# Attention, then a gated leaky-memory cell, output projection and layer normalisation

A Trainium2 kernel in raw Bass, and a series of changes to it. Each change is traced through the code, then its result is given.

The kernel walks over pairs of batch rows in a software pipeline: step `s` runs attention and gating for pair `s + 1` (flag `a`), the decaying-memory sums for pair `s` (flag `r`) and output and normalisation for pair `s - 1` (flag `z`). PE writes its products into two two-bank PSUM buffers `work[0]` and `work[1]` and, for the near sums, into `nearP`; ACT and DVE evacuate them. The near sums run as sixteen products in twelve groups; DVE places product 0 in `acc` and the rest in the four slots of `prod`, and Pool adds those into `acc`. SP loads and stores through single or parity buffers. Hand-written semaphores, whose counts in the loop are computed from `s`, order everything across engines, while order within an engine follows its queue or an explicit wait.

## The kernel

This version passes the check below.

~~~python
from contextlib import ExitStack
import concourse.bass as bass
from concourse import mybir
F32 = mybir.dt.float32
F32R = mybir.dt.float32r
I32 = mybir.dt.int32
ALU = mybir.AluOpType
ACT = mybir.ActivationFunctionType
AX_X = mybir.AxisListType.X
P = 128
def build(nc, x_pos, f_pos, x_chn, f_chn, stage, tau, wn2T, bn2, blendT, embed, tau_ctx, wgT, bg, wn1T, bn1, wsT, bs,
          wtT, bt, woT, gamma, beta, out):
    PAIRS, _, NB, ST, D = x_pos.shape
    _, _, CT, _, S = x_chn.shape
    B = PAIRS * NB
    NT = blendT.shape[1]
    NH = wn1T.shape[1]
    NSTAGE = embed.shape[0]
    CH = 16
    REP = P // NT
    KT = S // (REP * CH)
    N = NB * S
    CHN = N // CH
    EPS = 1e-5
    HC = CH // 2
    GROUPS = [(j,) for j in range(HC)] + [(j, j + 1) for j in range(HC, CH, 2)]
    NG = len(GROUPS)
    def width(j):
        return max((CH - j + 1) // 2 * 2, HC)
    NPROD = 4
    NADD = CH - 1
    FAR_AFTER = 9
    bias_d = nc.dram_tensor("bias_rows", (PAIRS, NB, S), F32, kind="Internal").ap()
    with ExitStack() as ctx:
        def sb(name, shape, dt=F32):
            return ctx.enter_context(nc.sbuf_tensor(name, shape, dt))
        def sem(name):
            return ctx.enter_context(nc.semaphore(name))
        ident = sb("ident", [P, P])
        zeros = sb("zeros", [P, S])
        WgT = sb("WgT", [P, 2 * CT, D])
        Wn1T = sb("Wn1T", [P, CT, P])
        Wn2T = sb("Wn2T", [P, REP, NT])
        WsT = sb("WsT", [P, CT, D])
        WtT = sb("WtT", [P, CT, D])
        WoT = sb("WoT", [P, CT, D])
        gammaB = sb("gammaB", [P, D])
        betaB = sb("betaB", [P, D])
        bgC = sb("bgC", [P, CT])
        bsC = sb("bsC", [P, CT])
        btC = sb("btC", [P, CT])
        bn1C = sb("bn1C", [P, 1])
        bn2C = sb("bn2C", [P, 1])
        tauC = sb("tauC", [P, 1])
        alphaC = sb("alphaC", [P, 1])
        tauX = sb("tauX", [P, 1])
        alphaX = sb("alphaX", [P, 1])
        decayX = sb("decayX", [P, S])
        blT = sb("blT", [P, CT, NT])
        blM = sb("blM", [P, CT])
        blS = sb("blS", [P, CT])
        blR = sb("blR", [P, CT])
        w4 = sb("w4", [P, CT, REP, NT])
        wrep = sb("wrep", [P, D])
        powers = sb("powers", [P, S + 1])
        chunkend = sb("chunkend", [P, P])
        leave = sb("leave", [P, P // CH, NT])
        read = sb("read", [P, KT, S])
        near = sb("near", [P, CH, D], F32R)
        stI = sb("stI", [NSTAGE, B], I32)
        stF = sb("stF", [NSTAGE, B])
        rowI = sb("rowI", [NSTAGE, 1], I32)
        rowF = sb("rowF", [NSTAGE, 1])
        hot = sb("hot", [NSTAGE, B])
        emb = sb("emb", [NSTAGE, S])
        biasR = sb("biasR", [B, S])
        Wgh, Wgl = sb("Wgh", [P, CT, D], F32R), sb("Wgl", [P, CT, D], F32R)
        Wn1h, Wn1l = sb("Wn1h", [P, CT, P], F32R), sb("Wn1l", [P, CT, P], F32R)
        Wsh, Wsl = sb("Wsh", [P, CT, D], F32R), sb("Wsl", [P, CT, D], F32R)
        negHalf = sb("negHalf", [P, NB * ST])
        xn = sb("xn", [P, NB, ST, D])
        kn = sb("kn", [P, NB, ST, D])
        xT = sb("xT", [P, CT, NB, S])
        kT = sb("kT", [P, CT, NB, S])
        bias = sb("bias", [P, NB, S])
        qT = sb("qT", [P, CT, NB, S])
        prob = sb("prob", [P, NB, ST, S])
        probT = sb("probT", [P, ST, NB, S])
        rowmax = sb("rowmax", [P, NB, ST])
        negmax = sb("negmax", [P, NB, ST])
        rowsum = sb("rowsum", [P, NB, ST])
        rowinv = sb("rowinv", [P, NB, ST])
        x2n = sb("x2n", [P, NB, ST, D])
        x2b = sb("x2b", [P, 2, NB, ST, D])
        x2T = sb("x2T", [P, CT, NB, S])
        x2h, x2l = sb("x2h", [P, CT, NB, S], F32R), sb("x2l", [P, CT, NB, S], F32R)
        cxT = sb("cxT", [P, CT, NB, S])
        h1 = sb("h1", [P, N])
        thM = sb("thM", [P, N])
        mN = sb("mN", [P, NB * ST, NT])
        ms = sb("ms", [P, 2, N], F32R)
        thG = sb("thG", [P, CT, N])
        gT = sb("gT", [P, 2, CT, N])
        gn = sb("gn", [P, NB, ST, D])
        lv = sb("lv", [P, NB * ST, P // CH, NT])
        Hw = sb("Hw", [P, NB, KT, D])
        prod = sb("prod", [P, NPROD, CT, N])
        farT = sb("farT", [P, CT, N])
        acc = sb("acc", [P, 2, CT, N])
        soma = sb("soma", [P, 2, CT, N])
        thT = sb("thT", [P, CT, N])
        sgT = sb("sgT", [P, CT, N])
        stats = sb("stats", [P, NB * ST, 6])
        both = sb("both", [P, NB * ST, 2])
        dif = sb("dif", [P, NB * ST])
        dif2 = sb("dif2", [P, NB * ST])
        mean = sb("mean", [P, NB * ST])
        varE = sb("varE", [P, NB * ST])
        rstd = sb("rstd", [P, NB * ST])
        cen = sb("cen", [P, NB * ST, D])
        y = sb("y", [P, 2, NB, ST, D])
        wide = prod[:, :, :, :].rearrange("p i t n -> p (i t n)").rearrange("p (j d) -> p j d", d=D)
        assert NPROD * CT * N == CH * D and CH % NPROD == 0
        nearP = [ctx.enter_context(nc.psum_tensor(f"nearP{i}", [P, CT, N], F32)) for i in range(2)]
        work = [ctx.enter_context(nc.psum_tensor(f"work{i}", [P, 2, N], F32)) for i in range(2)]
        w_in = sem("w_in")
        bias_out = sem("bias_out")
        x_in = sem("x_in")
        k_in = sem("k_in")
        xT_in = sem("xT_in")
        kT_in = sem("kT_in")
        bias_in = sem("bias_in")
        y_out = [sem(f"y_out{i}") for i in range(2)]
        w_late = sem("w_late")
        c_zero = sem("c_zero")
        c_ident, c_row, c_mask = sem("c_ident"), sem("c_row"), sem("c_mask")
        c_exp, c_blexp = sem("c_exp"), sem("c_blexp")
        c_bias_ps, c_wrep_ps, c_leave_ps = sem("c_bias_ps"), sem("c_wrep_ps"), sem("c_leave_ps")
        c_hot, c_blmax, c_w4 = sem("c_hot"), sem("c_blmax"), sem("c_w4")
        c_biasrow = sem("c_biasrow")
        c_chunkend, c_leave, c_const = sem("c_chunkend"), sem("c_leave"), sem("c_const")
        c_dve = sem("c_dve")
        q_pool = sem("q_pool")
        score_ps = sem("score_ps")
        max_dv, negmax_dv = sem("max_dv"), sem("negmax_dv")
        prob_sb = sem("prob_sb")
        rowinv_dv = sem("rowinv_dv")
        pT_ps, pT_sb = sem("pT_ps"), sem("pT_sb")
        att_ps = sem("att_ps")
        x2_dv = sem("x2_dv")
        x2b_pool = sem("x2b_pool")
        x2T_ps, x2T_sb = sem("x2T_ps"), sem("x2T_sb")
        x2l_dv = sem("x2l_dv")
        cx_dv = sem("cx_dv")
        h1_ps, h1_sb = sem("h1_ps"), sem("h1_sb")
        g_ps, thG_sb, g_dv = sem("g_ps"), sem("thG_sb"), sem("g_dv")
        m_ps, thM_sb, ms_dv = sem("m_ps"), sem("thM_sb"), sem("ms_dv")
        mN_ps, mN_sb = sem("mN_ps"), sem("mN_sb")
        lv_pool = sem("lv_pool")
        gn_ps, gn_sb = sem("gn_ps"), sem("gn_sb")
        st_ps, Hw_dv = sem("st_ps"), sem("Hw_dv")
        far_ps, far_sb = sem("far_ps"), sem("far_sb")
        near_ps, near_dv, near_pool = sem("near_ps"), sem("near_dv"), sem("near_pool")
        far_pool = sem("far_pool")
        soma_ps, soma_sb = sem("soma_ps"), sem("soma_sb")
        tg_ps, tg_sb, sg_dv = sem("tg_ps"), sem("tg_sb"), sem("sg_dv")
        o_ps, o_sb = sem("o_ps"), sem("o_sb")
        st_dv, both_dv, mean_dv, var_dv = sem("st_dv"), sem("both_dv"), sem("mean_dv"), sem("var_dv")
        rstd_pool = sem("rstd_pool")
        cen_dv, y_dv = sem("cen_dv"), sem("y_dv")
        NLOAD = 13 + 2 * REP
        NLATE = 2 + REP
        NZERO = 7
        def need(eng, s, value):
            if not isinstance(value, int) or value > 0:
                eng.wait_ge(s, value)
        def steps(eng, body):
            def peeled(s):
                body(s, s + 2 < PAIRS, s + 1 < PAIRS, 0 <= s < PAIRS, s >= 1, (s + 1) % 2, (s + 1) // 2)
            peeled(-1)
            peeled(0)
            with eng.Fori(0, (PAIRS - 4) // 2) as i:
                body(i * 2 + 1, True, True, True, True, 0, i + 1)
                body(i * 2 + 2, True, True, True, True, 1, i + 1)
            for s in range(PAIRS - 3, PAIRS + 1):
                peeled(s)
        block = ctx.enter_context(nc.Block())
        @block.sync
        def _(sp):
            def load_xT(pair):
                sp.dma_start(xT[:, :, :, :], x_chn[pair]).then_inc(xT_in, 16)
            def load_bias(pair):
                sp.dma_start(bias[:, :, :], bias_d[pair].partition_broadcast(P)).then_inc(bias_in, 16)
            def load_kT(pair):
                sp.dma_start(kT[:, :, :, :], f_chn[pair]).then_inc(kT_in, 16)
            def load_kn(pair):
                sp.dma_start(kn[:, :, :, :], f_pos[pair]).then_inc(k_in, 16)
            def load_xn(pair):
                sp.dma_start(xn[:, :, :, :], x_pos[pair]).then_inc(x_in, 16)
            load_xT(0)
            load_kT(0)
            loads = [
                (stI[:, :], stage.partition_broadcast(NSTAGE)), (emb[:, :], embed),
                (tauX[:, :], tau_ctx.partition_broadcast(P)),
                (blT[:, :, :], blendT.rearrange("(t p) n -> p t n", p=P)),
                (WgT[:, :, :], wgT.rearrange("(t p) n -> p t n", p=P)),
                (WsT[:, :, :], wsT.rearrange("(t p) n -> p t n", p=P)),
                (WtT[:, :, :], wtT.rearrange("(t p) n -> p t n", p=P)),
                (WoT[:, :, :], woT.rearrange("(t p) n -> p t n", p=P)),
                (gammaB[:, :], gamma.partition_broadcast(P)), (betaB[:, :], beta.partition_broadcast(P)),
                (bgC[:, :], bg), (bsC[:, :], bs), (btC[:, :], bt),
            ]
            for dst, src in loads:
                sp.dma_start(dst, src).then_inc(w_in, 16)
            for r in range(REP):
                sp.dma_start(tauC[r * NT:(r + 1) * NT, :], tau.rearrange("(n o) -> n o", o=1)).then_inc(w_in, 16)
                sp.dma_start(bn2C[r * NT:(r + 1) * NT, :], bn2.rearrange("(n o) -> n o", o=1)).then_inc(w_in, 16)
            assert len(loads) + 2 * REP == NLOAD
            sp.wait_ge(c_zero, NZERO)
            sp.dma_start(Wn1T[:, :, 0:NH], wn1T.rearrange("(t p) n -> p t n", p=P)).then_inc(w_late, 16)
            sp.dma_start(bn1C[0:NH, :], bn1.rearrange("(n o) -> n o", o=1)).then_inc(w_late, 16)
            for r in range(REP):
                sp.dma_start(Wn2T[0:NH, r, :], wn2T).then_inc(w_late, 16)
            load_kn(0)
            load_xn(0)
            sp.wait_ge(c_biasrow, 1)
            sp.dma_start(bias_d.rearrange("q b s -> (q b) s"), biasR[:, :]).then_inc(bias_out, 16)
            sp.wait_ge(bias_out, 16)
            load_bias(0)
            def load_next(s):
                need(sp, q_pool, s + 2)
                load_xT(s + 2)
                load_bias(s + 2)
                need(sp, score_ps, (s + 2) * 2)
                load_kT(s + 2)
                need(sp, att_ps, (s + 2) * 2)
                load_kn(s + 2)
                need(sp, x2_dv, (s + 2) * 4)
                load_xn(s + 2)
            def store_last(s, par):
                need(sp, y_dv, s * 4)
                sp.dma_start(out[s - 1], y[:, par]).then_inc(y_out[par], 16)
            load_next(-1)
            load_next(0)
            with sp.Fori(0, (PAIRS - 4) // 2) as i:
                for u in range(2):
                    load_next(i * 2 + 1 + u)
                    store_last(i * 2 + 1 + u, u)
            load_next(PAIRS - 3)
            for s in range(PAIRS - 3, PAIRS + 1):
                store_last(s, (s + 1) % 2)
            for par in range(2):
                sp.wait_ge(y_out[par], 16 * (PAIRS // 2 + 1))
        @block.gpsimd
        def _(pool):
            pool.memset(ident[:, :], 0.0).then_inc(c_zero, 1)
            pool.memset(zeros[:, :], 0.0).then_inc(c_zero, 1)
            pool.memset(Wn1T[:, :, :], 0.0).then_inc(c_zero, 1)
            pool.memset(Wn2T[:, :, :], 0.0).then_inc(c_zero, 1)
            pool.memset(bn1C[:, :], 0.0).then_inc(c_zero, 1)
            pool.memset(read[:, :, :], 0.0).then_inc(c_zero, 1)
            pool.memset(negHalf[:, :], -0.5).then_inc(c_zero, 1)
            pool.wait_ge(c_zero, NZERO)
            pool.affine_select(out=ident[:, :], in_=ident[:, :], compare_op=ALU.not_equal, fill=1.0, base=0,
                               pattern=[[-1, P]], channel_multiplier=1).then_inc(c_ident, 1)
            pool.iota(rowI[:, :], pattern=[[0, 1]], base=0, channel_multiplier=1).then_inc(c_row, 1)
            pool.wait_ge(c_leave, 1)
            pool.affine_select(out=leave[:, :, :], in_=leave[:, :, :], compare_op=ALU.is_ge, fill=0.0, base=0,
                               pattern=[[-CH, P // CH], [0, NT]], channel_multiplier=1).then_inc(c_mask, 1)
            pool.wait_ge(c_mask, 1)
            pool.affine_select(out=leave[:, :, :], in_=leave[:, :, :], compare_op=ALU.is_ge, fill=0.0,
                               base=CH - 1, pattern=[[CH, P // CH], [0, NT]],
                               channel_multiplier=-1).then_inc(c_mask, 1)
            pool.wait_ge(c_mask, 2)
            pool.wait_ge(w_in, 16 * NLOAD)
            def queries(pair):
                need(pool, xT_in, (pair + 1) * 16)
                need(pool, bias_in, (pair + 1) * 16)
                need(pool, score_ps, pair * 2)
                pool.tensor_tensor(qT[:, :, :, :], xT[:, :, :, :],
                                   bias[:, :, :].unsqueeze(1).to_broadcast([P, CT, NB, S]),
                                   ALU.add).then_inc(q_pool, 1)
            queries(0)
            def body(s, n, a, r, z, pa, h):
                pr = 1 - pa
                def add(j):
                    if not r:
                        return
                    need(pool, near_dv, s * CH + j + 1)
                    if j == FAR_AFTER + 1:
                        need(pool, far_pool, s + 1)
                    elif j > 1:
                        need(pool, near_pool, s * NADD + j - 1)
                    d = acc[:, pr].rearrange("p t (c k) -> p t c k", k=CH)[:, :, :, j:CH]
                    src = prod[:, j % NPROD, :, 0:CHN * (CH - j)].rearrange("p t (c k) -> p t c k", k=CH - j)
                    pool.tensor_tensor(d, d, src, ALU.add).then_inc(near_pool, 1)
                    if j == FAR_AFTER:
                        need(pool, far_sb, (s + 1) * 2)
                        need(pool, near_pool, s * NADD + j)
                        pool.tensor_tensor(acc[:, pr], acc[:, pr], farT[:, :, :], ALU.add)\
                            .then_inc(far_pool, 1)
                for j in range(1, 5):
                    add(j)
                if n:
                    queries(s + 2)
                for j in range(5, 8):
                    add(j)
                if z:
                    tail(s)
                for j in range(8, 10):
                    add(j)
                if a:
                    need(pool, x2_dv, (s + 2) * 4)
                    if z:
                        need(pool, y_dv, s * 4)
                    bb = betaB[:, :].unsqueeze(1).to_broadcast([P, NB * ST, D])
                    pool.tensor_tensor(x2b[:, pa].rearrange("p b t d -> p (b t) d"),
                                       x2n[:, :, :, :].rearrange("p b t d -> p (b t) d"), bb,
                                       ALU.add).then_inc(x2b_pool, 1)
                for j in range(10, CH):
                    add(j)
                if a:
                    need(pool, mN_sb, s + 2)
                    if r:
                        need(pool, st_ps, (s + 1) * 4)
                    each = [P, NB * ST, P // CH, NT]
                    pool.tensor_tensor(lv[:, :, :, :], mN[:, :, :].unsqueeze(2).to_broadcast(each),
                                       leave[:, :, :].unsqueeze(1).to_broadcast(each),
                                       ALU.mult).then_inc(lv_pool, 1)
            def tail(s):
                need(pool, var_dv, s)
                pool.tensor_tensor(rstd[:, :], varE[:, :], negHalf[:, :], ALU.pow).then_inc(rstd_pool, 1)
            steps(pool, body)
        @block.scalar
        def _(act):
            act.wait_ge(w_in, 16 * NLOAD)
            act.activation(alphaC[:, :], tauC[:, :], ACT.Exp).then_inc(c_exp, 1)
            act.activation(alphaX[:, :], tauX[:, :], ACT.Exp).then_inc(c_exp, 1)
            act.wait_ge(c_blmax, 1)
            for t in range(CT):
                act.activation(blT[:, t, :], blT[:, t, :], ACT.Exp, bias=blM[:, t:t + 1],
                               accum_out=blS[:, t:t + 1]).then_inc(c_blexp, 1)
            act.wait_ge(c_const, 1)
            def body(s, n, a, r, z, pa, h):
                pr = 1 - pa
                def exps(b):
                    need(act, negmax_dv, (s + 1) * 2 + b + 1)
                    if b == 0 and r:
                        need(act, rowinv_dv, s + 1)
                    for t in range(ST):
                        act.activation(prob[:, b, t, :], work[0][:, b, t * S:(t + 1) * S], ACT.Exp,
                                       bias=negmax[:, b, t:t + 1],
                                       accum_out=rowsum[:, b, t:t + 1]).then_inc(prob_sb, 1)
                if a:
                    exps(0)
                if r:
                    for b in range(NB):
                        need(act, gn_ps, s * 2 + b + 1)
                        act.copy(gn[:, b].rearrange("p t d -> p (t d)"), work[1][:, b, :]).then_inc(gn_sb, 1)
                if a:
                    exps(1)
                if z:
                    for t in range(CT):
                        need(act, tg_ps, (s - 1) * 2 + t + 1)
                        act.activation(thT[:, t, :], work[1][:, t, :], ACT.Tanh, bias=btC[:, t:t + 1],
                                       scale=0.5).then_inc(tg_sb, 1)
                if a:
                    for t in range(ST):
                        need(act, pT_ps, (s + 1) * 2 + t + 1)
                        act.copy(probT[:, t].rearrange("p b s -> p (b s)"), work[0][:, t, :]).then_inc(pT_sb, 1)
                if r:
                    for t in range(CT):
                        need(act, far_ps, s * 2 + t + 1)
                        if t == 0:
                            need(act, far_pool, s)
                        act.copy(farT[:, t, :], work[1][:, t, :]).then_inc(far_sb, 1)
                if r:
                    for t in range(CT):
                        need(act, soma_ps, s * 2 + t + 1)
                        act.activation(soma[:, pr, t, :], work[1][:, t, :], ACT.Gelu,
                                       bias=bsC[:, t:t + 1]).then_inc(soma_sb, 1)
                if a:
                    for t in range(CT):
                        need(act, x2T_ps, (s + 1) * 2 + t + 1)
                        act.copy(x2h[:, t].rearrange("p b s -> p (b s)"), work[0][:, t, :])
                        act.copy(x2T[:, t].rearrange("p b s -> p (b s)"), work[0][:, t, :]).then_inc(x2T_sb, 1)
                if z:
                    for b in range(NB):
                        need(act, o_ps, (s - 1) * 2 + b + 1)
                        if b == 0:
                            need(act, y_dv, (s - 1) * 4)
                        act.copy(cen[:, b * ST:(b + 1) * ST, :].rearrange("p t d -> p (t d)"),
                                 work[1][:, b, :]).then_inc(o_sb, 1)
                if a:
                    need(act, h1_ps, s + 2)
                    act.activation(h1[:, :], work[0][:, 0, :], ACT.Gelu, bias=bn1C[:, 0:1]).then_inc(h1_sb, 1)
                if a:
                    for t in range(CT):
                        need(act, g_ps, (s + 1) * 2 + t + 1)
                        act.activation(thG[:, t, :], work[1][:, t, :], ACT.Tanh, bias=bgC[:, t:t + 1],
                                       scale=0.5).then_inc(thG_sb, 1)
                        if t == 0:
                            need(act, m_ps, s + 2)
                            act.activation(thM[:, :], work[0][:, 0, :], ACT.Tanh, bias=bn2C[:, 0:1],
                                           scale=0.5).then_inc(thM_sb, 1)
                    need(act, mN_ps, s + 2)
                    if r:
                        need(act, lv_pool, s + 1)
                    act.activation(mN[:, :, :], work[0][:, 1, :].rearrange("p (q n) -> p q n", n=P)[:, :, 0:NT],
                                   ACT.Copy, bias=2.0).then_inc(mN_sb, 1)
            steps(act, body)
        @block.tensor
        def _(pe):
            pe.wait_ge(c_ident, 1)
            pe.wait_ge(c_hot, 1)
            pe.matmul(work[0][0:B, 0, 0:S], hot[:, :], emb[:, :], start=True, stop=True).then_inc(c_bias_ps, 1)
            pe.wait_ge(c_w4, 1)
            for t in range(CT):
                ins = pe.transpose(work[1][:, 0, t * P:(t + 1) * P],
                                   w4[:, t].rearrange("p r n -> p (r n)"), ident[:, :])
            ins.then_inc(c_wrep_ps, 1)
            pe.wait_ge(c_chunkend, 1)
            pe.transpose(work[1][:, 1, 0:P], chunkend[:, :], ident[:, :]).then_inc(c_leave_ps, 1)
            pe.wait_ge(c_const, 1)
            def transposes(dst, src_of, done):
                for t in range(2):
                    for i in range(N // P):
                        ins = pe.transpose(dst[:, t, i * P:(i + 1) * P], src_of(t, i), ident[:, :])
                    ins.then_inc(done, 1)
            def project(dst, weights, parts, done, free):
                for e in range(CT):
                    free(e)
                    for k, part in enumerate(parts):
                        ins = pe.matmul(dst[:, e, :], weights[:, k, e * P:(e + 1) * P], part,
                                        start=(k == 0), stop=(k == len(parts) - 1))
                    ins.then_inc(done, 1)
            def thrice(dst, lh, ll, rh, rl, first, last):
                pe.matmul(dst, lh, rh, start=first, stop=False)
                pe.matmul(dst, ll, rh, start=False, stop=False)
                return pe.matmul(dst, lh, rl, start=False, stop=last)
            def flat(v, k):
                return v[:, k].rearrange("p b s -> p (b s)")
            def body(s, n, a, r, z, pa, h):
                pr = 1 - pa
                def near_group(g):
                    if not r:
                        return
                    p = nearP[g % 2]
                    if g == 0:
                        need(pe, ms_dv, (s + 1) * 2)
                    last = GROUPS[g - 2][-1] + 1 if g >= 2 else GROUPS[NG - 2 + g][-1] + 1 - CH
                    need(pe, near_dv, s * CH + last)
                    for t in range(CT):
                        at = 0
                        for j in GROUPS[g]:
                            k = width(j)
                            ins = pe.matmul(p[:, t, at:at + CHN * k], near[:, j, t * P:(t + 1) * P],
                                            ms[:, pr, :].rearrange("p (c k) -> p c k", k=CH)[:, :, 0:k],
                                            start=True, stop=True)
                            at += CHN * k
                    ins.then_inc(near_ps, 1)
                def states(b):
                    dst = work[1]
                    for m in range(KT):
                        st = m // (KT // ST)
                        off = (m % (KT // ST)) * REP
                        ins = pe.matmul(dst[:, m // 2, (m % 2) * D:(m % 2 + 1) * D],
                                        lv[:, b * ST + st, off:off + REP, :].rearrange("p c n -> p (c n)"),
                                        gn[:, b, st, :], start=True, stop=True)
                        if m % 2:
                            ins.then_inc(st_ps, 1)
                if a:
                    need(pe, q_pool, s + 2)
                    need(pe, kT_in, (s + 2) * 16)
                    for b in range(NB):
                        if r:
                            need(pe, mN_sb if b else thM_sb, s + 1)
                        for t in range(ST):
                            for k in range(CT):
                                ins = pe.matmul(work[0][:, b, t * S:(t + 1) * S],
                                                qT[:, k, b, t * P:(t + 1) * P], kT[:, k, b, :],
                                                start=(k == 0), stop=(k == CT - 1))
                        ins.then_inc(score_ps, 1)
                if r:
                    need(pe, g_dv, (s + 1) * 2)
                    for b in range(NB):
                        for t in range(ST):
                            for k in range(CT):
                                ins = pe.transpose(work[1][:, b, t * D + k * P:t * D + (k + 1) * P],
                                                   gT[:, pr, k, b * S + t * P:b * S + (t + 1) * P], ident[:, :])
                        ins.then_inc(gn_ps, 1)
                near_group(0)
                near_group(1)
                if z:
                    need(pe, near_pool, s * NADD)
                    if not r:
                        need(pe, o_sb, (s - 1) * 2)
                    project(work[1], WtT, [acc[:, pa, k, :] for k in range(CT)], tg_ps,
                            lambda e: r and need(pe, gn_sb, s * 2 + e + 1))
                near_group(2)
                if a:
                    need(pe, prob_sb, (s + 2) * 4)
                    transposes(work[0], lambda t, i: prob[:, i // ST, i % ST, t * P:(t + 1) * P], pT_ps)
                if r:
                    need(pe, lv_pool, s + 1)
                    if z:
                        need(pe, tg_sb, s * 2)
                    need(pe, gn_sb, (s + 1) * 2)
                    states(0)
                near_group(3)
                if a:
                    need(pe, pT_sb, (s + 2) * 2)
                    need(pe, k_in, (s + 2) * 16)
                    for b in range(NB):
                        for t in range(ST):
                            for k in range(ST):
                                ins = pe.matmul(work[0][:, b, t * D:(t + 1) * D],
                                                probT[:, k, b, t * P:(t + 1) * P], kn[:, b, k, :],
                                                start=(k == 0), stop=(k == ST - 1))
                        ins.then_inc(att_ps, 1)
                if r:
                    need(pe, Hw_dv, s * 4 + 2)
                    states(1)
                near_group(4)
                if r:
                    need(pe, Hw_dv, (s + 1) * 4)
                    for t in range(CT):
                        for b in range(NB):
                            for m in range(KT):
                                ins = pe.matmul(work[1][:, t, b * S:(b + 1) * S],
                                                Hw[:, b, m, t * P:(t + 1) * P], read[:, m, :],
                                                start=(m == 0), stop=(m == KT - 1))
                        ins.then_inc(far_ps, 1)
                        near_group(5 + t)
                if r:
                    for e in range(CT):
                        need(pe, far_sb, s * 2 + e + 1)
                        cols = slice(e * P, (e + 1) * P)
                        for k in range(CT):
                            ins = thrice(work[1][:, e, :], Wsh[:, k, cols], Wsl[:, k, cols], flat(x2h, k),
                                         flat(x2l, k), k == 0, k == CT - 1)
                        ins.then_inc(soma_ps, 1)
                if a:
                    need(pe, x2_dv, (s + 2) * 4)
                    transposes(work[0], lambda t, i: x2n[:, i // ST, i % ST, t * P:(t + 1) * P], x2T_ps)
                near_group(7)
                if z:
                    need(pe, sg_dv, s * 2)
                    for b in range(NB):
                        if r:
                            need(pe, soma_sb, s * 2 + b + 1)
                        for t in range(ST):
                            for k in range(CT):
                                ins = pe.matmul(work[1][:, b, t * D:(t + 1) * D],
                                                sgT[:, k, b * S + t * P:b * S + (t + 1) * P], WoT[:, k, :],
                                                start=(k == 0), stop=(k == CT - 1))
                        ins.then_inc(o_ps, 1)
                if a:
                    need(pe, x2T_sb, (s + 2) * 2)
                    need(pe, x2l_dv, (s + 2) * 2)
                    for k in range(CT):
                        ins = thrice(work[0][:, 0, :], Wn1h[:, k, :], Wn1l[:, k, :], flat(x2h, k),
                                     flat(x2l, k), k == 0, k == CT - 1)
                    ins.then_inc(h1_ps, 1)
                near_group(8)
                if a:
                    if r and not z:
                        need(pe, soma_sb, (s + 1) * 2)
                for e in range(CT):
                    if a:
                        cols = slice(e * P, (e + 1) * P)
                        if z:
                            need(pe, o_sb, (s - 1) * 2 + e + 1)
                        for k in range(CT):
                            thrice(work[1][:, e, :], Wgh[:, k, cols], Wgl[:, k, cols], flat(x2h, k),
                                   flat(x2l, k), k == 0, False)
                        if e == 0:
                            need(pe, cx_dv, (s + 2) * 4)
                        for k in range(CT):
                            ins = pe.matmul(work[1][:, e, :], WgT[:, CT + k, cols], flat(cxT, k),
                                            start=False, stop=(k == CT - 1))
                        ins.then_inc(g_ps, 1)
                    if e == 0:
                        near_group(9)
                    if a and e == 0:
                        need(pe, h1_sb, s + 2)
                        pe.matmul(work[0][:, 0, :], Wn2T[:, :, :].rearrange("p r n -> p (r n)"), h1[:, :],
                                  start=True, stop=True).then_inc(m_ps, 1)
                if a:
                    need(pe, thM_sb, s + 2)
                    for i in range(N // P):
                        ins = pe.transpose(work[0][:, 1, i * P:(i + 1) * P], thM[:, i * P:(i + 1) * P],
                                           ident[:, :])
                    ins.then_inc(mN_ps, 1)
                near_group(10)
                near_group(11)
            steps(pe, body)
        @block.vector
        def _(dve):
            chain = [0]
            def link(ins):
                chain[0] += 1
                ins.then_inc(c_dve, 1)
                dve.wait_ge(c_dve, chain[0])
            dve.wait_ge(w_in, 16 * NLOAD)
            dve.wait_ge(c_row, 1)
            link(dve.tensor_copy(stF[:, :], stI[:, :]))
            link(dve.tensor_copy(rowF[:, :], rowI[:, :]))
            dve.tensor_scalar(hot[:, :], stF[:, :], rowF[:, 0:1], None, ALU.is_equal).then_inc(c_hot, 1)
            link(dve.tensor_reduce(blM[:, :], blT[:, :, :], AX_X, ALU.max))
            dve.tensor_scalar(blM[:, :], blM[:, :], -1.0, None, ALU.mult).then_inc(c_blmax, 1)
            dve.wait_ge(c_exp, 2)
            for a_ in (alphaC, alphaX):
                link(dve.tensor_scalar(a_[:, :], a_[:, :], 1.0, None, ALU.add))
                link(dve.reciprocal(a_[:, :], a_[:, :]))
            dve.wait_ge(c_zero, NZERO)
            dve.tensor_scalar(decayX[:, :], zeros[:, :], alphaX[:, 0:1], None, ALU.add)
            dve.memset(powers[:, 0:1], 1.0)
            link(dve.tensor_tensor_scan(powers[:, 1:S + 1], alphaC[:, 0:1].to_broadcast([P, S]), zeros[:, :],
                                        1.0, ALU.mult, ALU.add))
            ce = chunkend[:, :].rearrange("p (c k) -> p c k", k=CH)
            for k in range(CH):
                ins = dve.tensor_copy(ce[:, :, k], powers[:, CH - 1 - k:CH - k].to_broadcast([P, P // CH]))
            ins.then_inc(c_chunkend, 1)
            dve.wait_ge(c_blexp, CT)
            link(dve.reciprocal(blR[:, :], blS[:, :]))
            for t in range(CT):
                for r in range(REP):
                    ins = dve.tensor_scalar(w4[:, t, r, :], blT[:, t, :], blR[:, t:t + 1], 0.25,
                                            ALU.mult, ALU.mult)
            ins.then_inc(c_w4, 1)
            for c in range(S // CH - 1):
                kk, m, t0 = c % REP, c // REP, (c + 1) * CH
                dve.tensor_copy(read[kk * NT:(kk + 1) * NT, m, t0:S], powers[kk * NT:(kk + 1) * NT, 1:1 + S - t0])
            dve.wait_ge(c_bias_ps, 1)
            dve.tensor_copy(biasR[:, :], work[0][0:B, 0, 0:S]).then_inc(c_biasrow, 1)
            dve.wait_ge(c_wrep_ps, 1)
            link(dve.tensor_copy(wrep[:, :], work[1][:, 0, 0:D]))
            dve.wait_ge(c_leave_ps, 1)
            dve.tensor_copy(leave[:, :, :],
                            work[1][:, 1, 0:NT].unsqueeze(1).to_broadcast([P, P // CH, NT])).then_inc(c_leave, 1)
            for j in range(CH):
                ins = dve.tensor_scalar(wide[:, j, :], wrep[:, :], powers[:, j:j + 1], None, ALU.mult)
            link(ins)
            link(dve.tensor_copy(near[:, :, :], wide))
            for r in range(1, REP, 2):
                rows = slice(r * NT, (r + 1) * NT)
                dve.tensor_tensor(near[rows], wide[rows], near[rows].bitcast(F32), ALU.subtract)
            for v in (bgC, btC, bn2C):
                dve.tensor_scalar(v[:, :], v[:, :], 0.5, None, ALU.mult)
            link(dve.tensor_scalar(WoT[:, :, :], WoT[:, :, :], 0.5, None, ALU.mult))
            dve.wait_ge(w_late, 16 * NLATE)
            for w, hi, lo in ((WgT[:, 0:CT, :], Wgh, Wgl), (Wn1T[:, :, :], Wn1h, Wn1l), (WsT[:, :, :], Wsh, Wsl)):
                link(dve.tensor_copy(hi[:, :, :], w))
                ins = dve.tensor_tensor(lo[:, :, :], w, hi[:, :, :].bitcast(F32), ALU.subtract)
            ins.then_inc(c_const, 1)
            for par in range(2):
                dve.memset(y[:, par, 0, 0, 0:1], 0.0).then_inc(y_out[par], 16)
            def body(s, n, a, r, z, pa, h):
                def near_group(g):
                    if not r:
                        return
                    need(dve, near_ps, s * NG + g + 1)
                    at = 0
                    for j in GROUPS[g]:
                        n, m = width(j), CH - j
                        src = nearP[g % 2][:, :, at:at + CHN * n].rearrange("p t (c k) -> p t c k", k=n)
                        gv = gT[:, 1 - pa].rearrange("p t (c k) -> p t c k", k=CH)
                        dst = prod[:, j % NPROD, :, 0:CHN * m].rearrange("p t (c k) -> p t c k", k=m)
                        if j == 0:
                            dst = acc[:, 1 - pa].rearrange("p t (c k) -> p t c k", k=CH)
                        else:
                            need(dve, near_pool, s * NADD + (j - NPROD if j >= NPROD else j - NPROD + 1))
                        dve.tensor_tensor(dst, src[:, :, :, 0:m], gv[:, :, :, 0:m], ALU.mult)\
                           .then_inc(near_dv, 1)
                        at += CHN * n
                def gate(t):
                    need(dve, thG_sb, (s + 1) * 2 + t + 1)
                    if t == 0 and r:
                        need(dve, gn_ps, s * 2)
                    dve.scalar_tensor_tensor(out=gT[:, pa, t, :], in0=thG[:, t, :], scalar=1.0,
                                             in1=x2T[:, t].rearrange("p b s -> p (b s)"),
                                             op0=ALU.add, op1=ALU.mult).then_inc(g_dv, 1)
                def weigh_states(b):
                    for k in range(2):
                        need(dve, st_ps, s * 4 + 2 * b + k + 1)
                        dve.tensor_tensor(
                            Hw[:, b, 2 * k:2 * k + 2, :],
                            work[1][:, k, :].rearrange("p (m d) -> p m d", d=D),
                            wrep[:, :].unsqueeze(1).to_broadcast([P, 2, D]), ALU.mult).then_inc(Hw_dv, 1)
                if a:
                    for b in range(NB):
                        need(dve, score_ps, (s + 1) * 2 + b + 1)
                        dve.tensor_reduce(rowmax[:, b, :], work[0][:, b, :].rearrange("p (t s) -> p t s", s=S),
                                          AX_X, ALU.max).then_inc(max_dv, 1)
                        need(dve, max_dv, (s + 1) * 2 + b + 1)
                        dve.tensor_scalar(negmax[:, b, :], rowmax[:, b, :], -1.0, None, ALU.mult)\
                           .then_inc(negmax_dv, 1)
                near_group(0)
                near_group(1)
                if z:
                    for t in range(CT):
                        need(dve, tg_sb, (s - 1) * 2 + t + 1)
                        dve.scalar_tensor_tensor(out=sgT[:, t, :], in0=thT[:, t, :], scalar=1.0,
                                                 in1=soma[:, pa, t, :], op0=ALU.add, op1=ALU.mult)\
                           .then_inc(sg_dv, 1)
                near_group(2)
                if r:
                    weigh_states(0)
                if a:
                    need(dve, prob_sb, (s + 2) * 4)
                    dve.reciprocal(rowinv[:, :, :], rowsum[:, :, :]).then_inc(rowinv_dv, 1)
                near_group(3)
                if r:
                    weigh_states(1)
                near_group(4)
                if a:
                    need(dve, rowinv_dv, s + 2)
                    need(dve, x_in, (s + 2) * 16)
                    if r:
                        need(dve, x2b_pool, s + 1)
                    for b in range(NB):
                        need(dve, att_ps, (s + 1) * 2 + b + 1)
                        for t in range(ST):
                            dve.scalar_tensor_tensor(
                                out=x2n[:, b, t, :], in0=work[0][:, b, t * D:(t + 1) * D],
                                scalar=rowinv[:, b, t:t + 1], in1=xn[:, b, t, :],
                                op0=ALU.mult, op1=ALU.add).then_inc(x2_dv, 1)
                near_group(5)
                near_group(6)
                if a:
                    for k in range(CT):
                        need(dve, x2T_sb, (s + 1) * 2 + k + 1)
                        dve.tensor_tensor(x2l[:, k, :, :], x2T[:, k, :, :], x2h[:, k, :, :].bitcast(F32),
                                          ALU.subtract).then_inc(x2l_dv, 1)
                    for k in range(CT):
                        for b in range(NB):
                            dve.tensor_tensor_scan(cxT[:, k, b, :], decayX[:, :], x2T[:, k, b, :], 0.0,
                                                   ALU.mult, ALU.add).then_inc(cx_dv, 1)
                near_group(7)
                if z:
                    for q in range(NB * ST):
                        b, t = q // ST, q % ST
                        if t == 0:
                            need(dve, o_sb, (s - 1) * 2 + b + 1)
                        dve.bn_stats(stats[:, q, :], cen[:, q, :]).then_inc(st_dv, 1)
                    need(dve, st_dv, s * 4)
                    dve.tensor_tensor(both[:, :, :], stats[:, :, 1:3], stats[:, :, 4:6], ALU.add)\
                       .then_inc(both_dv, 1)
                    dve.tensor_tensor(dif[:, :], stats[:, :, 1], stats[:, :, 4], ALU.subtract)\
                       .then_inc(both_dv, 1)
                    need(dve, both_dv, s * 2)
                    dve.tensor_scalar(mean[:, :], both[:, :, 0], 0.5, None, ALU.mult).then_inc(mean_dv, 1)
                    dve.tensor_tensor(dif2[:, :], dif[:, :], dif[:, :], ALU.mult).then_inc(mean_dv, 1)
                    dve.tensor_scalar(varE[:, :], both[:, :, 1], 1.0 / D, EPS, ALU.mult, ALU.add)\
                       .then_inc(mean_dv, 1)
                    need(dve, mean_dv, s * 3)
                    dve.scalar_tensor_tensor(out=varE[:, :], in0=dif2[:, :], scalar=0.25, in1=varE[:, :],
                                             op0=ALU.mult, op1=ALU.add).then_inc(var_dv, 1)
                    for q in range(NB * ST):
                        dve.scalar_tensor_tensor(
                            out=cen[:, q, :], in0=cen[:, q, :], scalar=mean[:, q:q + 1],
                            in1=gammaB[:, :], op0=ALU.subtract, op1=ALU.mult).then_inc(cen_dv, 1)
                near_group(8)
                near_group(9)
                if a:
                    gate(0)
                if z:
                    need(dve, rstd_pool, s)
                    need(dve, x2b_pool, s)
                    need(dve, cen_dv, s * 4)
                    need(dve, y_out[pa], h * 16)
                    for q in range(NB * ST):
                        dve.scalar_tensor_tensor(
                            out=y[:, pa, q // ST, q % ST, :], in0=cen[:, q, :], scalar=rstd[:, q:q + 1],
                            in1=x2b[:, pa, q // ST, q % ST, :], op0=ALU.mult, op1=ALU.add).then_inc(y_dv, 1)
                if a:
                    need(dve, thM_sb, s + 2)
                    dve.tensor_scalar(ms[:, pa, :], thM[:, :], 2.0, None, ALU.add).then_inc(ms_dv, 1)
                    need(dve, ms_dv, (s + 1) * 2 + 1)
                    up = slice(P // 2, P)
                    dve.scalar_tensor_tensor(out=ms[up, pa, :], in0=thM[up, :], scalar=2.0,
                                             in1=ms[up, pa, :].bitcast(F32), op0=ALU.add, op1=ALU.subtract)\
                       .then_inc(ms_dv, 1)
                near_group(10)
                if a:
                    gate(1)
                near_group(11)
            steps(dve, body)
def kernel(x, fside_BxSxS_0, itok_B_0_5, condB_tauraws, cond_256, condB_bn2, cond_1024, L0_cond_braak_embed,
           L1_cond_tau_ctx, L1_cond_Wg, L1_cond_bg, L1_cond_Wn1, L1_cond_bn1, L1_cond_Wsoma, L1_cond_bsoma,
           L1_cond_Wtemp, L1_cond_btemp, L1_cond_Wout, L1_cond_gamma, L1_cond_beta):
    import numpy as np
    import concourse.bacc as bacc
    from concourse.bass_utils import run_bass_kernel_spmd
    def by_partition(v):
        return np.asarray(v).reshape(-1, P).T
    B, S, D = x.shape
    NB = 2
    def by_position(v):
        return np.asarray(v).reshape(B // NB, NB, S // P, P, D).transpose(0, 3, 1, 2, 4)
    def by_channel(v):
        return np.asarray(v).reshape(B // NB, NB, S, D // P, P).transpose(0, 4, 3, 1, 2)
    arrays = {
        "x_pos": by_position(x), "f_pos": by_position(fside_BxSxS_0),
        "x_chn": by_channel(x), "f_chn": by_channel(fside_BxSxS_0), "stage": itok_B_0_5, "tau": condB_tauraws,
        "wn2T": np.asarray(cond_256).T, "bn2": condB_bn2, "blendT": np.asarray(cond_1024).T,
        "embed": L0_cond_braak_embed, "tau_ctx": np.asarray(L1_cond_tau_ctx).reshape(1),
        "wgT": np.asarray(L1_cond_Wg).T, "bg": by_partition(L1_cond_bg), "wn1T": np.asarray(L1_cond_Wn1).T,
        "bn1": L1_cond_bn1, "wsT": np.asarray(L1_cond_Wsoma).T, "bs": by_partition(L1_cond_bsoma),
        "wtT": np.asarray(L1_cond_Wtemp).T, "bt": by_partition(L1_cond_btemp), "woT": np.asarray(L1_cond_Wout).T,
        "gamma": L1_cond_gamma, "beta": L1_cond_beta,
    }
    arrays = {"in_" + k: np.ascontiguousarray(v) for k, v in arrays.items()}
    nc = bacc.Bacc("TRN2", target_bir_lowering=False, num_devices=1)
    args = [nc.dram_tensor(k, v.shape, mybir.dt.from_np(v.dtype), kind="ExternalInput").ap()
            for k, v in arrays.items()]
    out = nc.dram_tensor("out", arrays["in_x_pos"].shape, F32, kind="ExternalOutput").ap()
    build(nc, *args, out)
    got = run_bass_kernel_spmd(nc, [arrays], core_ids=[0]).results[0]["out"]
    return got.transpose(0, 2, 3, 1, 4).reshape(B, S, D)
~~~

## The check

Each version is built for the chip and then run in the instruction-level simulator with its race detector on. The run must end, and the outputs must be finite and agree with the reference within bounds. A version can fail by a data race (a PSUM bank conflict among them), a semaphore race, a deadlock, NaN or inf, wrong values, a read of memory that it has not written, or a refusal by the build. The simulator fills memory that was never written with NaN and refuses most reads of bytes that still belong to an earlier tile.

## Change 1, to the kernel above

~~~diff
--- before.py
+++ after.py
@@ -150,7 +150,7 @@
         x2_dv = sem("x2_dv")
         x2b_pool = sem("x2b_pool")
         x2T_ps, x2T_sb = sem("x2T_ps"), sem("x2T_sb")
-        x2l_dv = sem("x2l_dv")
+        x2h_sb, x2l_dv = sem("x2h_sb"), sem("x2l_dv")
         cx_dv = sem("cx_dv")
         h1_ps, h1_sb = sem("h1_ps"), sem("h1_sb")
         g_ps, thG_sb, g_dv = sem("g_ps"), sem("thG_sb"), sem("g_dv")
@@ -317,7 +317,7 @@
                     pool.tensor_tensor(x2b[:, pa].rearrange("p b t d -> p (b t) d"),
                                        x2n[:, :, :, :].rearrange("p b t d -> p (b t) d"), bb,
                                        ALU.add).then_inc(x2b_pool, 1)
-                for j in range(10, CH):
+                for j in range(10, 12):
                     add(j)
                 if a:
                     need(pool, mN_sb, s + 2)
@@ -327,6 +327,8 @@
                     pool.tensor_tensor(lv[:, :, :, :], mN[:, :, :].unsqueeze(2).to_broadcast(each),
                                        leave[:, :, :].unsqueeze(1).to_broadcast(each),
                                        ALU.mult).then_inc(lv_pool, 1)
+                for j in range(12, CH):
+                    add(j)
             def tail(s):
                 need(pool, var_dv, s)
                 pool.tensor_tensor(rstd[:, :], varE[:, :], negHalf[:, :], ALU.pow).then_inc(rstd_pool, 1)
@@ -382,8 +384,11 @@
                 if a:
                     for t in range(CT):
                         need(act, x2T_ps, (s + 1) * 2 + t + 1)
-                        act.copy(x2h[:, t].rearrange("p b s -> p (b s)"), work[0][:, t, :])
+                        act.copy(x2h[:, t].rearrange("p b s -> p (b s)"), work[0][:, t, :]).then_inc(x2h_sb, 1)
                         act.copy(x2T[:, t].rearrange("p b s -> p (b s)"), work[0][:, t, :]).then_inc(x2T_sb, 1)
+                if a:
+                    need(act, h1_ps, s + 2)
+                    act.activation(h1[:, :], work[0][:, 0, :], ACT.Gelu, bias=bn1C[:, 0:1]).then_inc(h1_sb, 1)
                 if z:
                     for b in range(NB):
                         need(act, o_ps, (s - 1) * 2 + b + 1)
@@ -392,17 +397,13 @@
                         act.copy(cen[:, b * ST:(b + 1) * ST, :].rearrange("p t d -> p (t d)"),
                                  work[1][:, b, :]).then_inc(o_sb, 1)
                 if a:
-                    need(act, h1_ps, s + 2)
-                    act.activation(h1[:, :], work[0][:, 0, :], ACT.Gelu, bias=bn1C[:, 0:1]).then_inc(h1_sb, 1)
-                if a:
                     for t in range(CT):
                         need(act, g_ps, (s + 1) * 2 + t + 1)
                         act.activation(thG[:, t, :], work[1][:, t, :], ACT.Tanh, bias=bgC[:, t:t + 1],
                                        scale=0.5).then_inc(thG_sb, 1)
-                        if t == 0:
-                            need(act, m_ps, s + 2)
-                            act.activation(thM[:, :], work[0][:, 0, :], ACT.Tanh, bias=bn2C[:, 0:1],
-                                           scale=0.5).then_inc(thM_sb, 1)
+                    need(act, m_ps, s + 2)
+                    act.activation(thM[:, :], work[0][:, 0, :], ACT.Tanh, bias=bn2C[:, 0:1],
+                                   scale=0.5).then_inc(thM_sb, 1)
                     need(act, mN_ps, s + 2)
                     if r:
                         need(act, lv_pool, s + 1)
@@ -544,6 +545,13 @@
                     need(pe, x2_dv, (s + 2) * 4)
                     transposes(work[0], lambda t, i: x2n[:, i // ST, i % ST, t * P:(t + 1) * P], x2T_ps)
                 near_group(7)
+                if a:
+                    need(pe, x2T_sb, (s + 2) * 2)
+                    need(pe, x2l_dv, (s + 2) * 2)
+                    for k in range(CT):
+                        ins = thrice(work[0][:, 0, :], Wn1h[:, k, :], Wn1l[:, k, :], flat(x2h, k),
+                                     flat(x2l, k), k == 0, k == CT - 1)
+                    ins.then_inc(h1_ps, 1)
                 if z:
                     need(pe, sg_dv, s * 2)
                     for b in range(NB):
@@ -555,13 +563,6 @@
                                                 sgT[:, k, b * S + t * P:b * S + (t + 1) * P], WoT[:, k, :],
                                                 start=(k == 0), stop=(k == CT - 1))
                         ins.then_inc(o_ps, 1)
-                if a:
-                    need(pe, x2T_sb, (s + 2) * 2)
-                    need(pe, x2l_dv, (s + 2) * 2)
-                    for k in range(CT):
-                        ins = thrice(work[0][:, 0, :], Wn1h[:, k, :], Wn1l[:, k, :], flat(x2h, k),
-                                     flat(x2l, k), k == 0, k == CT - 1)
-                    ins.then_inc(h1_ps, 1)
                 near_group(8)
                 if a:
                     if r and not z:
@@ -731,9 +732,9 @@
                 if a:
                     for k in range(CT):
                         need(dve, x2T_sb, (s + 1) * 2 + k + 1)
-                        dve.tensor_tensor(x2l[:, k, :, :], x2T[:, k, :, :], x2h[:, k, :, :].bitcast(F32),
+                        dve.tensor_tensor(x2l[:, k].rearrange("p b s -> p (b s)"), work[0][:, k, :],
+                                          x2h[:, k].rearrange("p b s -> p (b s)").bitcast(F32),
                                           ALU.subtract).then_inc(x2l_dv, 1)
-                    for k in range(CT):
                         for b in range(NB):
                             dve.tensor_tensor_scan(cxT[:, k, b, :], decayX[:, :], x2T[:, k, b, :], 0.0,
                                                    ALU.mult, ALU.add).then_inc(cx_dv, 1)
@@ -774,6 +775,10 @@
                         dve.scalar_tensor_tensor(
                             out=y[:, pa, q // ST, q % ST, :], in0=cen[:, q, :], scalar=rstd[:, q:q + 1],
                             in1=x2b[:, pa, q // ST, q % ST, :], op0=ALU.mult, op1=ALU.add).then_inc(y_dv, 1)
+                near_group(10)
+                if a:
+                    gate(1)
+                near_group(11)
                 if a:
                     need(dve, thM_sb, s + 2)
                     dve.tensor_scalar(ms[:, pa, :], thM[:, :], 2.0, None, ALU.add).then_inc(ms_dv, 1)
@@ -782,10 +787,6 @@
                     dve.scalar_tensor_tensor(out=ms[up, pa, :], in0=thM[up, :], scalar=2.0,
                                              in1=ms[up, pa, :].bitcast(F32), op0=ALU.add, op1=ALU.subtract)\
                        .then_inc(ms_dv, 1)
-                near_group(10)
-                if a:
-                    gate(1)
-                near_group(11)
             steps(dve, body)
 def kernel(x, fside_BxSxS_0, itok_B_0_5, condB_tauraws, cond_256, condB_bn2, cond_1024, L0_cond_braak_embed,
            L1_cond_tau_ctx, L1_cond_Wg, L1_cond_bg, L1_cond_Wn1, L1_cond_bn1, L1_cond_Wsoma, L1_cond_bsoma,
~~~

The change reorders the `h1`, `cen`, `thM`, `ms` and `lv` work across engines and makes the `x2l` subtraction read `work[0]` directly, scanning each channel half straight after it. Two things are to be checked: whether every `work[0]` bank that `x2l` reads stays unwritten and free of ACT accesses until that read ends, and whether `lv`'s wait on `mN_sb` can be met with adds 12 to 15 pending.

ACT copies half `t` of `work[0]`, one 2 KiB bank, into `x2h` and then `x2T`; the second copy posts `x2T_sb`. DVE's subtraction of half `k` waits for `x2T_sb` at `(s + 1) * 2 + k + 1`, so in ACT's strict FIFO queue both copies of that bank have ended, and a remaining copy uses the other bank. PE's next write to `work[0]` is the `h1` product, behind `need(pe, x2l_dv, (s + 2) * 2)`, which counts both subtractions. ACT's next read there is the Gelu, behind `h1_ps`. Each subtraction has its bank alone.

On Pool, `lv` follows add 11. `mN_sb` needs the `thM` transposes, which PE issues after `near_group(9)`; that group needs `near_dv` at `s * 16 + 8`. Product 7, the eighth, needs no add after add 3. `thM` itself needs `m_ps` and two `g_ps`, all posted before those transposes, and DVE's `ms` is outside this chain. DVE's last products, 14 and 15, need adds 10 and 11, which precede `lv`. Adds 12 to 15 can wait behind it.

Verdict: it passes the check.

Result: the version passed the check.

## Change 2, to the kernel above

~~~diff
--- before.py
+++ after.py
@@ -150,7 +150,7 @@
         x2_dv = sem("x2_dv")
         x2b_pool = sem("x2b_pool")
         x2T_ps, x2T_sb = sem("x2T_ps"), sem("x2T_sb")
-        x2l_dv = sem("x2l_dv")
+        x2h_sb, x2l_dv = sem("x2h_sb"), sem("x2l_dv")
         cx_dv = sem("cx_dv")
         h1_ps, h1_sb = sem("h1_ps"), sem("h1_sb")
         g_ps, thG_sb, g_dv = sem("g_ps"), sem("thG_sb"), sem("g_dv")
@@ -382,7 +382,8 @@
                 if a:
                     for t in range(CT):
                         need(act, x2T_ps, (s + 1) * 2 + t + 1)
-                        act.copy(x2h[:, t].rearrange("p b s -> p (b s)"), work[0][:, t, :])
+                        act.copy(x2h[:, t].rearrange("p b s -> p (b s)"), work[0][:, t, :]).then_inc(x2h_sb, 1)
+                    for t in range(CT):
                         act.copy(x2T[:, t].rearrange("p b s -> p (b s)"), work[0][:, t, :]).then_inc(x2T_sb, 1)
                 if z:
                     for b in range(NB):
@@ -730,10 +731,12 @@
                 near_group(6)
                 if a:
                     for k in range(CT):
-                        need(dve, x2T_sb, (s + 1) * 2 + k + 1)
-                        dve.tensor_tensor(x2l[:, k, :, :], x2T[:, k, :, :], x2h[:, k, :, :].bitcast(F32),
+                        need(dve, x2h_sb, (s + 1) * 2 + k + 1)
+                        dve.tensor_tensor(x2l[:, k].rearrange("p b s -> p (b s)"), work[0][:, k, :],
+                                          x2h[:, k].rearrange("p b s -> p (b s)").bitcast(F32),
                                           ALU.subtract).then_inc(x2l_dv, 1)
                     for k in range(CT):
+                        need(dve, x2T_sb, (s + 1) * 2 + k + 1)
                         for b in range(NB):
                             dve.tensor_tensor_scan(cxT[:, k, b, :], decayX[:, :], x2T[:, k, b, :], 0.0,
                                                    ALU.mult, ALU.add).then_inc(cx_dv, 1)
~~~

The change has ACT finish both `x2h` copies before the `x2T` copies, and lets DVE compute `x2l` from `work[0]` after `x2h_sb`, leaving the `x2T_sb` wait to the scans. Two things are to be checked: whether DVE's read and ACT's `x2T` copy of one `work[0]` bank are kept apart, and whether the `h1` matmul overwrites `work[0]` only after both readers finish.

Each half of `work[0]` holds 512 F32 values per partition, one PSUM bank. ACT now runs both `x2h` copies, each posting `x2h_sb`, and then a second loop copies the same halves into `x2T`. DVE's subtraction waits on `need(dve, x2h_sb, (s + 1) * 2 + k + 1)` and reads `work[0][:, k, :]`. At `s = -1`, `k = 0` that count is 1, reached when ACT's first `x2h` copy ends. ACT still has the `x2h` copy of half 1 and the `x2T` copy of half 0 to run. The latter reads the bank DVE is reading, and its mark, `x2T_sb`, is awaited on DVE only before the scans. Nothing orders the two reads.

The Trainium skill's page "PSUM — Partial Sum Buffer" states that two engines on one bank and quadrant collide, reads against reads included, and that the hardware does not arbitrate, so on a chip the reads can return wrong data too.

The `h1` matmul waits for both `x2T_sb` and `x2l_dv` at `(s + 2) * 2`, so PE's overwrite is safe, but that wait does not separate the two readers.

Verdict: it fails with a data race.

Result: the version failed with a data race.

~~~text
PsumBankConflict: PSUM bank conflict (core 0): DVE READ(work0) and the earlier Activation READ(work0) both use PSUM bank 4, partitions 0-31, and nothing orders them: the earlier instruction is Activation instruction #13 and engine DVE is only synchronized with Activation instructions through #11. Two engines may not access one 2048-byte PSUM bank within the same 32-partition quadrant at the same time, reads included and whether or not their bytes overlap (here partitions 0-127 on Activation and 0-127 on DVE): the bank is one single-ported RAM per partition and the hardware does not arbitrate. On trn2 the NEFF runs to completion and NRT reports TRAINIUM_NC_ERROR_TYPE_PSUM_COLLISION (NRT_EXEC_COMPLETED_WITH_ERR, code 1004), a colliding read can return corrupted data and a colliding Activation or DVE write is mostly dropped; measured for every pairing of a PE write, an Activation read or write and a DVE read or write in one block, clean across quadrants and across banks. Order the two with a semaphore wait, or put them on different banks. (neuron-cc's scheduler fences such pairs, in a pass concourse does not run; Tile serializes the accesses to each PSUM bank.)
[cut]
~~~

## Change 3, on top of change 1

~~~diff
--- before.py
+++ after.py
@@ -376,16 +376,16 @@
                         if t == 0:
                             need(act, far_pool, s)
                         act.copy(farT[:, t, :], work[1][:, t, :]).then_inc(far_sb, 1)
+                if a:
+                    for t in range(CT):
+                        need(act, x2T_ps, (s + 1) * 2 + t + 1)
+                        act.copy(x2h[:, t].rearrange("p b s -> p (b s)"), work[0][:, t, :]).then_inc(x2h_sb, 1)
+                        act.copy(x2T[:, t].rearrange("p b s -> p (b s)"), work[0][:, t, :]).then_inc(x2T_sb, 1)
                 if r:
                     for t in range(CT):
                         need(act, soma_ps, s * 2 + t + 1)
                         act.activation(soma[:, pr, t, :], work[1][:, t, :], ACT.Gelu,
                                        bias=bsC[:, t:t + 1]).then_inc(soma_sb, 1)
-                if a:
-                    for t in range(CT):
-                        need(act, x2T_ps, (s + 1) * 2 + t + 1)
-                        act.copy(x2h[:, t].rearrange("p b s -> p (b s)"), work[0][:, t, :]).then_inc(x2h_sb, 1)
-                        act.copy(x2T[:, t].rearrange("p b s -> p (b s)"), work[0][:, t, :]).then_inc(x2T_sb, 1)
                 if a:
                     need(act, h1_ps, s + 2)
                     act.activation(h1[:, :], work[0][:, 0, :], ACT.Gelu, bias=bn1C[:, 0:1]).then_inc(h1_sb, 1)
@@ -533,6 +533,9 @@
                                                 start=(m == 0), stop=(m == KT - 1))
                         ins.then_inc(far_ps, 1)
                         near_group(5 + t)
+                if a:
+                    need(pe, x2_dv, (s + 2) * 4)
+                    transposes(work[0], lambda t, i: x2n[:, i // ST, i % ST, t * P:(t + 1) * P], x2T_ps)
                 if r:
                     for e in range(CT):
                         need(pe, far_sb, s * 2 + e + 1)
@@ -541,9 +544,6 @@
                             ins = thrice(work[1][:, e, :], Wsh[:, k, cols], Wsl[:, k, cols], flat(x2h, k),
                                          flat(x2l, k), k == 0, k == CT - 1)
                         ins.then_inc(soma_ps, 1)
-                if a:
-                    need(pe, x2_dv, (s + 2) * 4)
-                    transposes(work[0], lambda t, i: x2n[:, i // ST, i % ST, t * P:(t + 1) * P], x2T_ps)
                 near_group(7)
                 if a:
                     need(pe, x2T_sb, (s + 2) * 2)
@@ -581,20 +581,18 @@
                             ins = pe.matmul(work[1][:, e, :], WgT[:, CT + k, cols], flat(cxT, k),
                                             start=False, stop=(k == CT - 1))
                         ins.then_inc(g_ps, 1)
-                    if e == 0:
-                        near_group(9)
-                    if a and e == 0:
-                        need(pe, h1_sb, s + 2)
-                        pe.matmul(work[0][:, 0, :], Wn2T[:, :, :].rearrange("p r n -> p (r n)"), h1[:, :],
-                                  start=True, stop=True).then_inc(m_ps, 1)
+                    near_group(9 + e)
+                if a:
+                    need(pe, h1_sb, s + 2)
+                    pe.matmul(work[0][:, 0, :], Wn2T[:, :, :].rearrange("p r n -> p (r n)"), h1[:, :],
+                              start=True, stop=True).then_inc(m_ps, 1)
+                near_group(11)
                 if a:
                     need(pe, thM_sb, s + 2)
                     for i in range(N // P):
                         ins = pe.transpose(work[0][:, 1, i * P:(i + 1) * P], thM[:, i * P:(i + 1) * P],
                                            ident[:, :])
                     ins.then_inc(mN_ps, 1)
-                near_group(10)
-                near_group(11)
             steps(pe, body)
         @block.vector
         def _(dve):
@@ -728,7 +726,6 @@
                                 scalar=rowinv[:, b, t:t + 1], in1=xn[:, b, t, :],
                                 op0=ALU.mult, op1=ALU.add).then_inc(x2_dv, 1)
                 near_group(5)
-                near_group(6)
                 if a:
                     for k in range(CT):
                         need(dve, x2T_sb, (s + 1) * 2 + k + 1)
@@ -738,6 +735,7 @@
                         for b in range(NB):
                             dve.tensor_tensor_scan(cxT[:, k, b, :], decayX[:, :], x2T[:, k, b, :], 0.0,
                                                    ALU.mult, ALU.add).then_inc(cx_dv, 1)
+                near_group(6)
                 near_group(7)
                 if z:
                     for q in range(NB * ST):
~~~

The change moves the `x2n` transposes and `x2h`/`x2T` copies ahead of the soma work, and shifts near groups around the `x2l`, `m_ps` and `mN_ps` steps. Two things are to be checked: whether PE's waits in `near_group(9)` to `near_group(11)` can be met in the order DVE reaches those groups, and whether the soma matmuls read `x2h` and `x2l` of the pair they belong to.

With `last = GROUPS[g - 2][-1] + 1`, PE's groups 9, 10 and 11 wait for `near_dv` at `s * 16` plus 8, 10 and 12. DVE posts those counts in its own groups 7, 8 and 9, all ahead of `gate(0)` and of its wait on `thM_sb`. Its group 9 needs PE's `near_group(9)`, which PE issues before groups 10 and 11, and adds 6 and 7, which Pool runs before `tail(s)`. These waits can be met.

The soma matmuls of step `s` read `flat(x2h, k)` and `flat(x2l, k)` of pair `s`. PE now issues the transposes of pair `s + 1` before them, and those post `x2T_ps`. ACT's `x2h` copy waits for `x2T_ps` at `(s + 1) * 2 + t + 1` and stands ahead of ACT's wait on `soma_ps`.

At `s = 0`, `t = 0` the count is 3. The transposes of half 0 reach it with all twelve soma matmuls still behind them on PE. ACT can write pair 1 into `x2h[:, 0]` while the `e = 1` matmul with `Wsl` has yet to read pair 0. `x2l` is exposed likewise, but DVE writes it only after `x2T_sb`, so the `x2h` write comes first.

Verdict: it fails with a data race.

Result: the version failed with a data race.

~~~text
RaceCondition: Single-core race (core 0)
WRITE(x2h) without proper synchronization with prior op READ(x2h) which is PE instruction #149, but this WRITE is only synchronized with PE instructions through #137.
Prior Instruction I-1269 :  PE Matmult out=[dt.float32@work1_set+512:[[1024, 128], [1, 512]]] in=[dt.float32r@x2h_set:[[1024, 128], [1, 512]], dt.float32r@Wsl_set+128:[[512, 128], [1, 128]]] start_tensor_calc=False stop_tensor_calc=False tile_size=(128, 128) tile_position=(0, 0) 
Current Instruction I-786 : ACT TensorCopy wait:S[x2T_ps]>=3 out=[dt.float32r@x2h_set:[[1024, 128], [1, 512]]] in=[dt.float32@work0_set:[[1024, 128], [1, 512]]]  update:S[x2h_sb]++1
~~~

## Change 4, on top of change 1

~~~diff
--- before.py
+++ after.py
@@ -581,20 +581,18 @@
                             ins = pe.matmul(work[1][:, e, :], WgT[:, CT + k, cols], flat(cxT, k),
                                             start=False, stop=(k == CT - 1))
                         ins.then_inc(g_ps, 1)
-                    if e == 0:
-                        near_group(9)
-                    if a and e == 0:
-                        need(pe, h1_sb, s + 2)
-                        pe.matmul(work[0][:, 0, :], Wn2T[:, :, :].rearrange("p r n -> p (r n)"), h1[:, :],
-                                  start=True, stop=True).then_inc(m_ps, 1)
+                    near_group(9 + e)
+                if a:
+                    need(pe, h1_sb, s + 2)
+                    pe.matmul(work[0][:, 0, :], Wn2T[:, :, :].rearrange("p r n -> p (r n)"), h1[:, :],
+                              start=True, stop=True).then_inc(m_ps, 1)
+                near_group(11)
                 if a:
                     need(pe, thM_sb, s + 2)
                     for i in range(N // P):
                         ins = pe.transpose(work[0][:, 1, i * P:(i + 1) * P], thM[:, i * P:(i + 1) * P],
                                            ident[:, :])
                     ins.then_inc(mN_ps, 1)
-                near_group(10)
-                near_group(11)
             steps(pe, body)
         @block.vector
         def _(dve):
@@ -775,10 +773,6 @@
                         dve.scalar_tensor_tensor(
                             out=y[:, pa, q // ST, q % ST, :], in0=cen[:, q, :], scalar=rstd[:, q:q + 1],
                             in1=x2b[:, pa, q // ST, q % ST, :], op0=ALU.mult, op1=ALU.add).then_inc(y_dv, 1)
-                near_group(10)
-                if a:
-                    gate(1)
-                near_group(11)
                 if a:
                     need(dve, thM_sb, s + 2)
                     dve.tensor_scalar(ms[:, pa, :], thM[:, :], 2.0, None, ALU.add).then_inc(ms_dv, 1)
@@ -787,6 +781,10 @@
                     dve.scalar_tensor_tensor(out=ms[up, pa, :], in0=thM[up, :], scalar=2.0,
                                              in1=ms[up, pa, :].bitcast(F32), op0=ALU.add, op1=ALU.subtract)\
                        .then_inc(ms_dv, 1)
+                near_group(10)
+                if a:
+                    gate(1)
+                near_group(11)
             steps(dve, body)
 def kernel(x, fside_BxSxS_0, itok_B_0_5, condB_tauraws, cond_256, condB_bn2, cond_1024, L0_cond_braak_embed,
            L1_cond_tau_ctx, L1_cond_Wg, L1_cond_bg, L1_cond_Wn1, L1_cond_bn1, L1_cond_Wsoma, L1_cond_bsoma,
~~~

The change issues PE's `m_ps` matmul after both gate projections and `near_group(10)`, puts `near_group(11)` before the `thM` transposes, and returns DVE's `ms` ahead of its last near groups. Two things are to be checked: whether the `near_dv` counts PE awaits there are reached before DVE blocks on `thM_sb`, and whether ACT's order of `thG` and `thM` agrees with PE's.

PE's groups 9, 10 and 11 wait for `near_dv` at `s * 16` plus 8, 10 and 12, from `GROUPS[g - 2][-1] + 1`. DVE posts counts 9 and 10 in its `near_group(8)` and 11 and 12 in its `near_group(9)`, both ahead of `gate(0)`, `y` and `need(dve, thM_sb, s + 2)`. Products 8 to 11 need `near_pool` at `s * 15` plus 4 to 7, and Pool runs adds 1 to 7 before `tail(s)`. PE thus passes group 10, the `m_ps` matmul and group 11 without DVE having `thM`. After `ms`, products 12 to 15 need adds 8 to 11, which Pool runs ahead of `lv`.

ACT runs `thG` for `t = 0`, `thG` for `t = 1`, then `thM`. PE posts `g_ps` twice, then `m_ps`, and only then waits on `thM_sb` for the transposes. The second projection needs `o_sb` and the `m_ps` matmul needs `h1_sb`; ACT posts both before its first `thG`. Of these three activations, DVE's `gate(0)` needs that first `thG` alone. The two orders agree and no wait closes a circle.

Verdict: it passes the check.

Result: the version passed the check.

## Change 5, to the kernel above

~~~diff
--- before.py
+++ after.py
@@ -150,7 +150,7 @@
         x2_dv = sem("x2_dv")
         x2b_pool = sem("x2b_pool")
         x2T_ps, x2T_sb = sem("x2T_ps"), sem("x2T_sb")
-        x2l_dv = sem("x2l_dv")
+        x2h_sb, x2l_dv = sem("x2h_sb"), sem("x2l_dv")
         cx_dv = sem("cx_dv")
         h1_ps, h1_sb = sem("h1_ps"), sem("h1_sb")
         g_ps, thG_sb, g_dv = sem("g_ps"), sem("thG_sb"), sem("g_dv")
@@ -382,7 +382,8 @@
                 if a:
                     for t in range(CT):
                         need(act, x2T_ps, (s + 1) * 2 + t + 1)
-                        act.copy(x2h[:, t].rearrange("p b s -> p (b s)"), work[0][:, t, :])
+                        act.copy(x2h[:, t].rearrange("p b s -> p (b s)"), work[0][:, t, :]).then_inc(x2h_sb, 1)
+                    for t in range(CT):
                         act.copy(x2T[:, t].rearrange("p b s -> p (b s)"), work[0][:, t, :]).then_inc(x2T_sb, 1)
                 if z:
                     for b in range(NB):
~~~

The change splits ACT's copy loop so that both `x2h` halves are copied before either `x2T` half, and adds an increment of the new semaphore `x2h_sb`. Two things are to be checked: whether each `x2T_sb` count DVE awaits still covers the `x2T` and `x2h` halves it then reads, and whether `work[0]` keeps the transposes until ACT's last copy ends.

DVE awaits `x2T_sb` at `(s + 1) * 2 + k + 1` and then reads `x2T[:, k, :, :]` and `x2h[:, k, :, :]`. Each `x2T` copy adds one to that semaphore, two per pair, so the count for `k = 0` arrives with the copy of half 0 and the count for `k = 1` with that of half 1. Both `x2h` copies stand earlier on ACT, whose queue the Trainium skill's page "PSUM — Partial Sum Buffer" calls strict FIFO. Each awaited count therefore covers the `x2T` half and both `x2h` halves.

The first loop waits for `x2T_ps` up to `(s + 2) * 2`, so both banks of `work[0]` are filled before the second loop reads them. PE posts those two counts from one run of transposes behind one `x2_dv` wait, so they need nothing from ACT's first loop. PE's next write to `work[0]` is the `h1` product, behind `need(pe, x2T_sb, (s + 2) * 2)`, the count of ACT's last copy. The transposes stay in place until it ends. DVE reads only SBUF here, and `x2h_sb` merely counts.

Verdict: it passes the check.

Result: the version passed the check.

## Change 6, to the kernel above

~~~diff
--- before.py
+++ after.py
@@ -580,20 +580,18 @@
                             ins = pe.matmul(work[1][:, e, :], WgT[:, CT + k, cols], flat(cxT, k),
                                             start=False, stop=(k == CT - 1))
                         ins.then_inc(g_ps, 1)
-                    if e == 0:
-                        near_group(9)
-                    if a and e == 0:
-                        need(pe, h1_sb, s + 2)
-                        pe.matmul(work[0][:, 0, :], Wn2T[:, :, :].rearrange("p r n -> p (r n)"), h1[:, :],
-                                  start=True, stop=True).then_inc(m_ps, 1)
+                    near_group(9 + e)
+                if a:
+                    need(pe, h1_sb, s + 2)
+                    pe.matmul(work[0][:, 0, :], Wn2T[:, :, :].rearrange("p r n -> p (r n)"), h1[:, :],
+                              start=True, stop=True).then_inc(m_ps, 1)
+                near_group(11)
                 if a:
                     need(pe, thM_sb, s + 2)
                     for i in range(N // P):
                         ins = pe.transpose(work[0][:, 1, i * P:(i + 1) * P], thM[:, i * P:(i + 1) * P],
                                            ident[:, :])
                     ins.then_inc(mN_ps, 1)
-                near_group(10)
-                near_group(11)
             steps(pe, body)
         @block.vector
         def _(dve):
~~~

The change issues PE's `m_ps` matmul after both gate projections, with `near_group(9)` and `near_group(10)` inside that loop and `near_group(11)` before the `thM` transposes. Two things are to be checked: whether PE reaches the `m_ps` matmul without needing the second `thG` activation, which ACT runs after `thM`, and whether the `near_dv` counts awaited by the moved groups precede DVE's wait on `thM_sb`.

ACT runs `thG` for `t = 0`, then `thM` behind `need(act, m_ps, s + 2)`, then `thG` for `t = 1`. PE must now finish projection `e = 1` before the `m_ps` matmul. That projection writes `work[1][:, 1, :]` and waits on `o_sb` at `(s - 1) * 2 + 2`, posted by ACT's `cen` copies, and the matmul waits on `h1_sb`; both stand ahead of the first `thG` on ACT. PE reaches `m_ps` with the second `thG` still to run, and ACT then finds its second `g_ps` already posted.

Groups 9, 10 and 11 on PE wait for `near_dv` at `s * 16` plus 8, 10 and 12. DVE's `near_group(7)`, `near_group(8)` and `near_group(9)` post these, all before `gate(0)` and `need(dve, thM_sb, s + 2)`. Products 8 to 11 need adds 4 to 7, which Pool runs before `tail(s)`. So PE issues `m_ps` and passes group 11 while DVE waits for `thM`. PE thus fills groups 10 and 11 with no further count from DVE, their products 12 to 15 need adds 8 to 11, and Pool runs all adds before `lv`.

Verdict: it passes the check.

Result: the version passed the check.
